# A change to a kernel

A Trainium2 kernel in raw Bass. Each change is traced through the code before it is run; then its result is given, and at the end why.

## The inputs

From the reference program:

~~~python
kernel_name = 'mk_xattn_ffn_d1_seqx_r4_bcf1e5'
~~~

The reference program's inputs, by name, type and shape:

~~~text
x: float32 [16, 256, 512]
ctx_2048: float32 [16, 256, 512]
L0_xattn_time_decay: float32 [512]
L0_xattn_time_first: float32 [512]
L0_ffn_w_up_q: int32 [2048, 512]
L0_ffn_w_up_scale: float32 [2048, 8]
L0_ffn_b_up: float32 [2048]
L0_ffn_w_up_lora_a: float32 [512, 16]
L0_ffn_w_up_lora_b: float32 [16, 2048]
L0_ffn_w_down_q: int32 [512, 2048]
L0_ffn_w_down_scale: float32 [512, 32]
L0_ffn_b_down: float32 [512]
L0_ffn_w_down_lora_a: float32 [2048, 16]
L0_ffn_w_down_lora_b: float32 [16, 512]
~~~

## The kernel

This version passes the check below. Parts that the changes do not touch are left out, as marked.

~~~python
from contextlib import ExitStack
import concourse.bass as bass
from concourse import mybir
F32 = mybir.dt.float32
F32R = mybir.dt.float32r
I32 = mybir.dt.int32
ALU = mybir.AluOpType
ACT = mybir.ActivationFunctionType
P = 128
BATCH = 16
SEQ = 256
D = 512
HID = 2048
RANK = 16
BLOCK = 64
ZERO = 7.5
EPS = 1e-5
PAIR = 2 * SEQ
NPAIR = BATCH * SEQ // PAIR
KT = D // P
HT = HID // P
JT = PAIR // P
NB = D // BLOCK
DB = KT * (P // BLOCK)
# ... lines 25 to 31 stand in the diff
    ot = out.rearrange("(n j p) d -> n j p d", p=P, j=JT)
    vt = ctx_t.rearrange("(c p) (n t) -> n c p t", p=P, t=PAIR)
    with ExitStack() as ctx:
        def sb(name, shape, dt=F32):
            return ctx.enter_context(nc.sbuf_tensor(name, shape, dt))
        def psum(name):
            return ctx.enter_context(nc.psum_tensor(name, [P, 512], F32))
        def sem(name):
            return ctx.enter_context(nc.semaphore(name))
        up_hi = sb("up_hi", [P, KT, HID], F32R)
        up_lo = sb("up_lo", [P, KT, HID], F32R)
        dn_hi = sb("dn_hi", [P, HT, D], F32R)
# ... lines 44 to 50 stand in the diff
        bias_up = sb("bias_up", [P, HT])
        bias_dn = sb("bias_dn", [P, D])
        ident = sb("ident", [P, P])
        par = sb("par", [P, 2, KT])
        base = sb("base", [P, KT])
        half = sb("half", [P, JT])
        eps = sb("eps", [P, JT])
        expo = sb("expo", [P, 3, KT])
        omega = sb("omega", [P, KT])
        alpha = sb("alpha", [P, KT])
        beta = sb("beta", [P, KT])
        xin = sb("xin", [P, JT, D])
        mix = sb("mix", [P, JT, D])
        res = sb("res", [P, JT, D])
        rows_raw = res[0:LORA_ROWS, 0, :]
# ... lines 66 to 81 left out
        n_hi = sb("n_hi", [P, KT, PAIR], F32R)
        n_lo = sb("n_lo", [P, KT, PAIR], F32R)
# ... lines 84 to 86 left out
        turn = [psum("turn0"), psum("turn1")]
        y1 = [psum("y1_0"), psum("y1_1")]
        acc = [psum(f"acc{t}") for t in range(JT)]
        par_in = sem("par_in")
        lora_in = sem("lora_in")
        bias_up_in = sem("bias_up_in")
# ... lines 93 to 99 stand in the diff
        v_in = [sem(f"v_in{s}") for s in range(2)]
        stored = [sem(f"stored{j}") for j in range(JT)]
        const_set = sem("const_set")
        id_zero = sem("id_zero")
        id_done = sem("id_done")
        par_step = sem("par_step")
        par_done = sem("par_done")
        rows_hi = sem("rows_hi")
        rows_lo = sem("rows_lo")
        rows_done = sem("rows_done")
# ... lines 110 to 115 stand in the diff
        wlo_done = sem("wlo_done")
        bn1_done = sem("bn1_done")
        mv1_done = sem("mv1_done")
        stats_there = sem("stats_there")
        ln1_step = sem("ln1_step")
# ... lines 121 to 127 left out
        den_done = sem("den_done")
# ... lines 129 to 131 left out
        wkv_done = sem("wkv_done")
        yt_done = sem("yt_done")
        x1_done = sem("x1_done")
# ... lines 135 to 140 left out
        nhi_done = sem("nhi_done")
        nlo_done = sem("nlo_done")
        up_done = sem("up_done")
        relu_done = sem("relu_done")
        hhi_done = sem("hhi_done")
        hlo_done = sem("hlo_done")
        down_done = sem("down_done")
# ... lines 148 to 165 stand in the diff
                sp.dma_start(xin[:, j, :], xt[q, j]).then_inc(x_in[j], 16)
            def load_v(q, c):
                sp.dma_start(vin[:, c % 2, :], vt[q, c]).then_inc(v_in[c % 2], 16)
            for j in range(JT):
                load_mix(0, j)
            sp.dma_start(par[:, 0, :], decay).then_inc(par_in, 16)
            sp.dma_start(par[:, 1, :], first).then_inc(par_in, 16)
# ... lines 173 to 188 stand in the diff
                    sp.wait_ge(nt_done, KT * q)
                    for j in range(JT):
                        load_mix(q, j)
                    sp.wait_ge(kv_done, KT * q)
                    load_v(q, 0)
                    load_v(q, 1)
                if not is_first:
                    for j in range(JT):
                        sp.wait_ge(out_done, JT * p - JT + j + 1)
# ... lines 198 to 219 stand in the diff
            pair(NPAIR - 1, False, True)
            for j in range(JT):
                sp.wait_ge(out_done, JT * (NPAIR - 1) + j + 1)
                sp.dma_start(ot[NPAIR - 1, j], res[:, j, :]).then_inc(stored[j], 16)
            for j in range(JT):
                sp.wait_ge(stored[j], 16 * NPAIR)
        @block.gpsimd
        def _(pool):
            nc.gpsimd.memset(ident[:], 0.0).then_inc(id_zero, 1)
            nc.gpsimd.memset(base[:], 2.718281828459045).then_inc(const_set, 1)
            nc.gpsimd.memset(half[:], -0.5).then_inc(const_set, 1)
            nc.gpsimd.memset(eps[:], EPS).then_inc(const_set, 1)
# ... lines 232 to 248 stand in the diff
                nc.gpsimd.tensor_scalar(neg1[:], mv1[:, :, 0], -1.0, None, ALU.mult).then_inc(ln1_step, 1)
                pool.wait_ge(ln1_step, 3 * q + 2)
                nc.gpsimd.tensor_tensor(rstd1[:], var1[:], half[:], ALU.pow).then_inc(ln1_step, 1)
                pool.wait_ge(ln1_step, 3 * q + 3)
                nc.gpsimd.tensor_tensor(shift1[:], neg1[:], rstd1[:], ALU.mult).then_inc(ln1_done, 1)
            def ln2(q):
                pool.wait_ge(mv2_done, JT * q + JT)
                nc.gpsimd.tensor_tensor(var2[:], mv2[:, :, 1], eps[:], ALU.add).then_inc(ln2_step, 1)
                pool.wait_ge(ln2_step, q + 1)
                nc.gpsimd.tensor_tensor(rstd2[:], var2[:], half[:], ALU.pow).then_inc(ln2_done, 1)
            def wkv(q, c):
                pool.wait_ge(num_done, KT * q + c + 1)
                y = mix[:, :, c * P:(c + 1) * P]
                nc.gpsimd.tensor_tensor(y, y, den[:].rearrange("p (j t) -> p j t", t=P),
                                        ALU.mult).then_inc(wkv_done, 1)
            def residual(p, j, is_first):
                if not is_first:
                    pool.wait_ge(stored[j], 16 * p)
                nc.gpsimd.tensor_tensor(res[:, j, :], xin[:, j, :], bias_dn[:], ALU.add).then_inc(res_done, 1)
            def hidden_lo(p, i, is_first):
                pool.wait_ge(hhi_done, HT * p + i + 1)
                if not is_first or i >= 2:
                    pool.wait_ge(down_done, HT * p + i - 1)
                nc.gpsimd.tensor_tensor(h_lo[:, i % 2, :], relu[:], h_hi[:, i % 2, :].bitcast(F32),
                                        ALU.subtract).then_inc(hlo_done, 1)
            def weight_lo(n):
                i = n // 2
                pool.wait_ge(whi_done, n + 1)
                if n % 2 == 0:
                    cut = slice(i * P, (i + 1) * P)
                    nc.gpsimd.tensor_tensor(up_lo[:, :, cut], wq_up[:, i % 2, :].rearrange("p (k h) -> p k h", h=P),
                                            up_hi[:, :, cut].bitcast(F32), ALU.subtract).then_inc(wlo_done, 1)
# ... lines 281 to 303 stand in the diff
                    if is_last:
                        continue
                    q = p + 1
                    if i == 0:
                        ln1(q)
                    if i in (4, 5, 7, 8):
                        wkv(q, (4, 5, 7, 8).index(i))
                    if i == 12:
                        ln2(q)
            pair(0, True, False)
            with pool.Fori(1, NPAIR - 1) as p:
                pair(p, False, False)
# ... lines 316 to 326 stand in the diff
                                         ACT.Copy).then_inc(whi_done, 1)
                else:
                    nc.scalar.activation(dn_hi[:, i, :], full, ACT.Copy).then_inc(whi_done, 1)
            def exp_k(q, j):
                nc.scalar.activation(mix[:, j, :], mix[:, j, :], ACT.Exp, bias=shift1[:, j:j + 1],
                                     scale=rstd1[:, j:j + 1]).then_inc(e_done, 1)
            def exp_scaled(q, c, is_first, bank):
                act.wait_ge(et_done, KT * q + c + 1)
                if not is_first or c >= 1:
                    act.wait_ge(pastb_done, 3 * (KT * q + c))
                nc.scalar.activation(ea[:], bank[:], ACT.Copy, scale=alpha[:, c:c + 1]).then_inc(ea_done, 1)
            def kv_scaled(q, c, is_first):
                act.wait_ge(kv_done, KT * q + c + 1)
# ... lines 340 to 348 stand in the diff
                    act.wait_ge(hlo_done, HT * p + i)
                nc.scalar.activation(relu[:], y1[i % 2][:], ACT.Relu, bias=bias_up[:, i:i + 1]).then_inc(relu_done, 1)
                if not is_first or i >= 2:
                    act.wait_ge(down_done, HT * p + i - 1)
                act.wait_ge(relu_done, HT * p + i + 1)
                nc.scalar.activation(h_hi[:, i % 2, :], relu[:], ACT.Copy).then_inc(hhi_done, 1)
# ... lines 355 to 377 stand in the diff
                    if i in (1, 2):
                        act.wait_ge(ln1_done, q + 1)
                        exp_k(q, 2 * (i - 1))
                        exp_k(q, 2 * (i - 1) + 1)
                    if 4 <= i < 4 + KT:
                        kv_scaled(q, i - 4, False)
                    if 3 <= i < 3 + KT:
# ... lines 385 to 408 stand in the diff
                nc.vector.tensor_copy(rows[:], rows_raw).then_inc(rows_hi, 1)
                dve.wait_ge(rows_hi, 1)
                for a in (0, LORA_DN):
                    nc.vector.tensor_tensor(rows[a:a + 2 * RANK, :], rows_raw[a:a + 2 * RANK, :],
                                            rows[a:a + 2 * RANK, :].bitcast(F32), ALU.subtract).then_inc(rows_lo, 1)
                dve.wait_ge(rows_lo, 2)
# ... lines 415 to 432 stand in the diff
                    nc.vector.bn_stats(st1[:, j, :], mix[:, j, :]).then_inc(bn1_done, 1)
                dve.wait_ge(bn1_done, JT * q + JT)
                dve.sem_inc(stats_there, 1)
                for j in range(JT):
                    nc.vector.bn_aggr(mv1[:, j, :], st1[:, j, :]).then_inc(mv1_done, 1)
            def scan(state, step, c, done):
                for s in range(2):
                    a = s * SEQ
                    nc.vector.tensor_tensor_scan(state[:, a + 1:a + SEQ],
                                                 omega[:, c:c + 1].broadcast_to([P, SEQ - 1]),
                                                 step[:, a:a + SEQ - 1], 0.0, ALU.mult, ALU.add).then_inc(done, 1)
                nc.vector.tensor_copy(state[:, 0:PAIR:SEQ], step[:, 0:PAIR:SEQ]).then_inc(done, 1)
            def denominator(q, c, is_first, e_t):
                done = KT * q + c
                dve.wait_ge(ea_done, done + 1)
                dve.wait_ge(v_in[c % 2], 32 * q + 16 * (c // 2 + 1))
                if not is_first or c >= 1:
                    dve.wait_ge(num_done, done)
                nc.vector.tensor_tensor(kv[:], e_t[:], vin[:, c % 2, :], ALU.mult).then_inc(kv_done, 1)
                scan(past, ea, c, pastb_done)
                if not is_first or c >= 1:
                    dve.wait_ge(wkv_done, done)
                dve.wait_ge(pastb_done, 3 * done + 3)
                nc.vector.scalar_tensor_tensor(out=den[:], in0=e_t[:], scalar=beta[:, c:c + 1], in1=past[:],
                                               op0=ALU.mult, op1=ALU.add).then_inc(den_done, 1)
                dve.wait_ge(den_done, done + 1)
                nc.vector.reciprocal(den[:], den[:]).then_inc(rec_done, 1)
            def numerator(q, c):
# ... lines 461 to 464 left out
                nc.vector.scalar_tensor_tensor(out=mix[:, :, c * P:(c + 1) * P],
                                               in0=kv[:].rearrange("p (j t) -> p j t", t=P),
                                               scalar=beta[:, c:c + 1],
                                               in1=past[:].rearrange("p (j t) -> p j t", t=P),
                                               op0=ALU.mult, op1=ALU.add).then_inc(num_done, 1)
            def add_x(q, j, bank):
                dve.wait_ge(x_in[j], 16 * q + 16)
                dve.wait_ge(yt_done, JT * q + j + 1)
                nc.vector.tensor_tensor(xin[:, j, :], bank[:], xin[:, j, :], ALU.add).then_inc(x1_done, 1)
# ... lines 474 to 485 stand in the diff
                dve.sem_inc(stats_there, 1)
                for j in range(JT):
                    nc.vector.bn_aggr(mv2[:, j, :], st2[:, j, :]).then_inc(mv2_done, 1)
                dve.wait_ge(ln2_done, q + 1)
# ... lines 490 to 498 stand in the diff
                if t < JT - 1:
                    dve.wait_ge(acc_done, (JT - 1) * p + t + 1)
                else:
# ... lines 502 to 538 stand in the diff
            with dve.Fori(1, NPAIR - 1) as p:
                pair(p, False, False)
# ... lines 541 to 565 stand in the diff
                for j in range(JT):
                    last = nc.tensor.transpose(bank[:, j * P:(j + 1) * P], mix[:, j, c * P:(c + 1) * P], ident[:])
                last.then_inc(et_done, 1)
            def turn_y(q, j, bank):
# ... lines 570 to 582 stand in the diff
                    pe.wait_ge(nlo_done, KT * p + KT)
                if not is_first or i >= 2:
                    pe.wait_ge(relu_done, HT * p + i - 1)
                if is_first:
                    pe.wait_ge(wlo_done, 2 * i + 1)
                cut = slice(i * P, (i + 1) * P)
                for k in range(KT):
                    nc.tensor.matmul(y1[i % 2][:], up_hi[:, k, cut], n_hi[:, k, :], start=(k == 0), stop=False)
                    nc.tensor.matmul(y1[i % 2][:], up_hi[:, k, cut], n_lo[:, k, :], start=False, stop=False)
                    last = nc.tensor.matmul(y1[i % 2][:], up_lo[:, k, cut], n_hi[:, k, :], start=False,
                                            stop=(k == KT - 1))
                last.then_inc(up_done, 1)
            def down(p, i, is_first):
                pe.wait_ge(hlo_done, HT * p + i + 1)
                if is_first:
                    pe.wait_ge(wlo_done, 2 * i + 2)
                for t in range(JT):
                    if i == 0 and not is_first:
                        pe.wait_ge(out_done, JT * p - JT + t + 1)
                    rows = slice(t * P, (t + 1) * P)
                    hi, lo = h_hi[:, i % 2, rows], h_lo[:, i % 2, rows]
                    nc.tensor.matmul(acc[t][:], hi, dn_hi[:, i, :], start=(i == 0), stop=False)
                    nc.tensor.matmul(acc[t][:], hi, dn_lo[:, i, :], start=False, stop=False)
                    last = nc.tensor.matmul(acc[t][:], lo, dn_hi[:, i, :], start=False, stop=(i == HT - 1))
                    if i == HT - 1 and t < JT - 1:
# ... lines 608 to 643 stand in the diff
                            pe.wait_ge(e_done, JT * q + JT)
                        if is_first and c == 0:
                            pe.wait_ge(nlo_done, KT * q)
                        elif is_first:
                            pe.wait_ge(den_done, KT * q + c)
                        elif c < 2:
                            pe.wait_ge(nlo_done, KT * q - 1 + c)
                        else:
                            pe.wait_ge(den_done, KT * q + c - 1)
                        turn_e(q, c, turn[1] if is_first else turn[c % 2])
                    if not is_last and i in (10, 11):
                        for j in (2 * (i - 10), 2 * (i - 10) + 1):
                            if j == 0:
                                pe.wait_ge(wkv_done, KT * q + KT)
                            if is_first and j == 0:
                                pe.wait_ge(den_done, KT * q + KT)
                            elif is_first:
                                pe.wait_ge(x1_done, JT * q + j)
                            elif j < 2:
                                pe.wait_ge(den_done, KT * q + 3 + j)
                            else:
                                pe.wait_ge(x1_done, JT * q + j - 1)
                            turn_y(q, j, turn[1] if is_first else turn[j % 2])
# ... lines 667 to 674 stand in the diff
                pair(p, False, False)
            pair(NPAIR - 1, False, True)
def kernel(x, ctx_2048, L0_xattn_time_decay, L0_xattn_time_first, L0_ffn_w_up_q, L0_ffn_w_up_scale,
           L0_ffn_b_up, L0_ffn_w_up_lora_a, L0_ffn_w_up_lora_b, L0_ffn_w_down_q, L0_ffn_w_down_scale,
           L0_ffn_b_down, L0_ffn_w_down_lora_a, L0_ffn_w_down_lora_b):
# ... lines 680 to 684 left out
    gap = np.zeros((LORA_DN - LORA, 1), np.float32)
    a_up, b_up_l = np.asarray(L0_ffn_w_up_lora_a), np.asarray(L0_ffn_w_up_lora_b)
    a_dn, b_dn_l = np.asarray(L0_ffn_w_down_lora_a), np.asarray(L0_ffn_w_down_lora_b)
    rows = np.concatenate([a_up.T] * 3 + [gap.repeat(D, 1)] + [b_dn_l] * 3)
    cols = np.concatenate([b_up_l] * 3 + [gap.repeat(HID, 1)] + [a_dn.T] * 3)
    arrays = {
        "x": lay(np.asarray(x).reshape(BATCH * SEQ, D)),
        "ctx_t": lay(np.asarray(ctx_2048).transpose(2, 0, 1).reshape(D, BATCH * SEQ)),
        "decay": lay(np.asarray(L0_xattn_time_decay).reshape(KT, P).T),
        "first": lay(np.asarray(L0_xattn_time_first).reshape(KT, P).T),
        "q_up": lay(np.asarray(L0_ffn_w_up_q).reshape(HT, P, D)),
        "q_dn": lay(np.asarray(L0_ffn_w_down_q).reshape(KT, P, HT, P).transpose(2, 1, 0, 3).reshape(HT, P, D)),
        "w_scales": lay(np.concatenate([
            np.asarray(L0_ffn_w_up_scale).reshape(HT, P, NB),
            np.asarray(L0_ffn_w_down_scale).reshape(KT, P, HT, P // BLOCK).transpose(2, 1, 0, 3).reshape(HT, P, DB),
        ], axis=2)),
        "b_up": lay(np.asarray(L0_ffn_b_up).reshape(HT, P).T),
        "b_dn": lay(np.asarray(L0_ffn_b_down).reshape(1, D)),
        "lora_rows": lay(rows),
        "lora_cols": lay(cols.reshape(LORA_ROWS, HT, P).transpose(1, 0, 2)),
# ... lines 705 to 708 left out
    out = nc.dram_tensor("out", (BATCH * SEQ, D), F32, kind="ExternalOutput").ap()
    build(nc, *args, out)
    done = run_bass_kernel_spmd(nc, [{f"in_{n}": a for n, a in arrays.items()}], core_ids=[0])
    return done.results[0]["out"].reshape(BATCH, SEQ, D)
~~~

## The check

Each version is built for the chip and then run in the instruction-level simulator with its race detector on. The run must end, and the outputs must be finite and agree with the reference within bounds. A version can fail by a data race, a semaphore race, a deadlock, NaN or inf, wrong values, a read of memory that it has not written, or a refusal by the build. The simulator fills memory that was never written with NaN and refuses most reads of bytes that still belong to an earlier tile.

## Change 1, to the kernel above

~~~diff
--- before.py
+++ after.py
@@ -25,7 +25,13 @@
 LORA = 3 * RANK
 LORA_DN = 64
 LORA_ROWS = LORA_DN + LORA
-AHEAD = 2
+EARLY = 14
+BY_DVE = 4
+def weight_tiles(step):
+    n = EARLY + step + min(max(step - 9, 0), 3)
+    if 9 <= step < 12:
+        return [n], [n + 1]
+    return [], [n] if n < 2 * HT else []
 BN = 6
 def build(nc, x, ctx_t, decay, first, q_up, q_dn, w_scales, b_up, b_dn, lora_rows, lora_cols, out):
     xt = x.rearrange("(n j p) d -> n j p d", p=P, j=JT)
@@ -44,7 +50,7 @@
         dn_lo = sb("dn_lo", [P, HT, D], F32R)
         wq_up = sb("wq_up", [P, 2, D])
         wq_dn = sb("wq_dn", [P, 2, D])
-        scales = sb("scales", [P, 2, NB + DB])
+        scales = sb("scales", [P, 4, NB + DB])
         rows = sb("rows", [LORA_ROWS, D], F32R)
         cols_raw = sb("cols_raw", [LORA_ROWS, 2, P])
         cols = sb("cols", [LORA_ROWS, 2, P], F32R)
@@ -93,7 +99,7 @@
         bias_dn_in = sem("bias_dn_in")
         qup_in = [sem(f"qup_in{s}") for s in range(2)]
         qdn_in = [sem(f"qdn_in{s}") for s in range(2)]
-        scale_in = [sem(f"scale_in{s}") for s in range(2)]
+        scale_in = [sem(f"scale_in{s}") for s in range(4)]
         col_in = [sem(f"col_in{s}") for s in range(2)]
         x_mix = [sem(f"x_mix{j}") for j in range(JT)]
         x_in = [sem(f"x_in{j}") for j in range(JT)]
@@ -110,6 +116,8 @@
         cols_hi = sem("cols_hi")
         cols_done = sem("cols_done")
         deq_done = sem("deq_done")
+        centred = sem("centred")
+        pool_deq_done = sem("pool_deq_done")
         wt_done = sem("wt_done")
         full_done = sem("full_done")
         whi_done = sem("whi_done")
@@ -148,18 +156,22 @@
         acc_done = sem("acc_done")
         res_done = sem("res_done")
         out_done = sem("out_done")
-        prep = [(y1[0], y1[1]), (acc[0], acc[1])]
+        n_bank0 = [turn[0], turn[1], acc[0], acc[1]]
+        def weight_bank(n):
+            return y1[n % 2] if n < EARLY else turn[0]
         block = ctx.enter_context(nc.Block())
         @block.sync
         def _(sp):
-            def load_weights(i):
-                if i >= 2:
-                    sp.wait_ge(wlo_done, 2 * (i - 1))
-                    sp.wait_ge(cols_done, 2 * (i - 1))
-                sp.dma_start(scales[:, i % 2, :], w_scales[i]).then_inc(scale_in[i % 2], 16)
-                sp.dma_start(wq_up[:, i % 2, :].bitcast(I32), q_up[i]).then_inc(qup_in[i % 2], 16)
-                sp.dma_start(wq_dn[:, i % 2, :].bitcast(I32), q_dn[i]).then_inc(qdn_in[i % 2], 16)
-                sp.dma_start(cols_raw[:, i % 2, :], lora_cols[i]).then_inc(col_in[i % 2], 16)
+            def load_weights(n):
+                i = n // 2
+                if n >= 4:
+                    sp.wait_ge(wlo_done, n - 3)
+                if n % 2 == 0:
+                    sp.dma_start(scales[:, i % 4, :], w_scales[i]).then_inc(scale_in[i % 4], 16)
+                    sp.dma_start(wq_up[:, i % 2, :].bitcast(I32), q_up[i]).then_inc(qup_in[i % 2], 16)
+                else:
+                    sp.dma_start(wq_dn[:, i % 2, :].bitcast(I32), q_dn[i]).then_inc(qdn_in[i % 2], 16)
+                    sp.dma_start(cols_raw[:, i % 2, :], lora_cols[i]).then_inc(col_in[i % 2], 16)
             def load_mix(q, j):
                 sp.dma_start(mix[:, j, :], xt[q, j]).then_inc(x_mix[j], 16)
             def load_x(q, j):
@@ -173,16 +185,19 @@
             load_v(0, 0)
             load_v(0, 1)
             sp.dma_start(rows_raw, lora_rows).then_inc(lora_in, 16)
-            load_weights(0)
-            load_weights(1)
+            for n in range(4):
+                load_weights(n)
             sp.dma_start(bias_up[:], b_up).then_inc(bias_up_in, 16)
             sp.dma_start(bias_dn[:], b_dn.broadcast_to([P, D])).then_inc(bias_dn_in, 16)
             for j in range(JT):
                 load_x(0, j)
+            for n in range(4, 8):
+                load_weights(n)
             for c in range(2, KT):
                 sp.wait_ge(kv_done, c - 1)
                 load_v(0, c)
-                load_weights(c)
+            for n in range(8, EARLY):
+                load_weights(n)
             def pair(p, is_first, is_last):
                 if not is_last:
                     q = p + 1
@@ -198,22 +213,20 @@
                         sp.dma_start(ot[p - 1, j], res[:, j, :]).then_inc(stored[j], 16)
                 if not is_last:
                     if is_first:
-                        load_weights(AHEAD + 2)
-                        load_weights(AHEAD + 3)
+                        for n in range(EARLY, EARLY + 6):
+                            load_weights(n)
                     for j in range(JT):
                         sp.wait_ge(res_done, JT * p + j + 1)
                         load_x(q, j)
-                        if is_first and j % 2:
-                            load_weights(AHEAD + 4 + j // 2)
                     for c in range(2, KT):
+                        if is_first:
+                            load_weights(EARLY + 2 + 2 * c)
+                            load_weights(EARLY + 3 + 2 * c)
                         sp.wait_ge(kv_done, KT * q + c - 1)
                         load_v(q, c)
-                        if is_first:
-                            load_weights(2 * c + AHEAD + 2)
-                            load_weights(2 * c + AHEAD + 3)
                     if is_first:
-                        for i in range(2 * KT + AHEAD + 2, HT):
-                            load_weights(i)
+                        for n in range(EARLY + 2 + 2 * KT, 2 * HT):
+                            load_weights(n)
             pair(0, True, False)
             with sp.Fori(1, NPAIR - 1) as p:
                 pair(p, False, False)
@@ -232,17 +245,6 @@
             pool.wait_ge(id_zero, 1)
             nc.gpsimd.affine_select(out=ident[:], in_=ident[:], compare_op=ALU.not_equal, fill=1.0, base=0,
                                     pattern=[[-1, P]], channel_multiplier=1).then_inc(id_done, 1)
-            pool.wait_ge(par_in, 32)
-            pool.wait_ge(const_set, 3)
-            nc.gpsimd.tensor_tensor(expo[:, 0, :], base[:], par[:, 0, :], ALU.pow).then_inc(par_step, 1)
-            nc.gpsimd.tensor_scalar(expo[:, 1, :], par[:, 1, :], 0.0, -1.0, ALU.max, ALU.mult).then_inc(par_step, 1)
-            nc.gpsimd.tensor_scalar(expo[:, 2, :], par[:, 1, :], 0.0, None, ALU.min).then_inc(par_step, 1)
-            pool.wait_ge(par_step, 3)
-            nc.gpsimd.tensor_scalar(expo[:, 0, :], expo[:, 0, :], -1.0, None, ALU.mult).then_inc(par_step, 1)
-            nc.gpsimd.tensor_tensor(alpha[:], base[:], expo[:, 1, :], ALU.pow).then_inc(par_done, 1)
-            nc.gpsimd.tensor_tensor(beta[:], base[:], expo[:, 2, :], ALU.pow).then_inc(par_done, 1)
-            pool.wait_ge(par_step, 4)
-            nc.gpsimd.tensor_tensor(omega[:], base[:], expo[:, 0, :], ALU.pow).then_inc(par_done, 1)
             def ln1(q):
                 pool.wait_ge(mv1_done, JT * q + JT)
                 nc.gpsimd.tensor_tensor(var1[:], mv1[:, :, 1], eps[:], ALU.add).then_inc(ln1_step, 1)
@@ -281,23 +283,56 @@
                 else:
                     nc.gpsimd.tensor_tensor(dn_lo[:, i, :], wq_dn[:, i % 2, :], dn_hi[:, i, :].bitcast(F32),
                                             ALU.subtract).then_inc(wlo_done, 1)
+            def weight_scale(n):
+                i = n // 2
+                raw = (wq_dn if n % 2 else wq_up)[:, i % 2, :].rearrange("p (b e) -> p b e", e=BLOCK)
+                scale = scales[:, i % 4, NB:NB + DB, None] if n % 2 else scales[:, i % 4, 0:NB, None]
+                pool.wait_ge(scale_in[i % 4], 16 * (i // 4 + 1))
+                pool.wait_ge(centred, n - BY_DVE + 1)
+                nc.gpsimd.tensor_tensor(raw, raw, scale.broadcast_to([P, D // BLOCK, BLOCK]),
+                                        ALU.mult).then_inc(pool_deq_done, 1)
+            pool.wait_ge(par_in, 32)
+            pool.wait_ge(const_set, 3)
+            nc.gpsimd.tensor_tensor(expo[:, 0, :], base[:], par[:, 0, :], ALU.pow).then_inc(par_step, 1)
             ln1(0)
-            weight_lo(0)
-            weight_lo(1)
+            nc.gpsimd.tensor_scalar(expo[:, 1, :], par[:, 1, :], 0.0, -1.0, ALU.max, ALU.mult).then_inc(par_step, 1)
+            nc.gpsimd.tensor_scalar(expo[:, 2, :], par[:, 1, :], 0.0, None, ALU.min).then_inc(par_step, 1)
+            pool.wait_ge(par_step, 3)
+            nc.gpsimd.tensor_scalar(expo[:, 0, :], expo[:, 0, :], -1.0, None, ALU.mult).then_inc(par_step, 1)
+            nc.gpsimd.tensor_tensor(alpha[:], base[:], expo[:, 1, :], ALU.pow).then_inc(par_done, 1)
+            pool.wait_ge(par_step, 4)
+            nc.gpsimd.tensor_tensor(omega[:], base[:], expo[:, 0, :], ALU.pow).then_inc(par_done, 1)
+            nc.gpsimd.tensor_tensor(beta[:], base[:], expo[:, 2, :], ALU.pow).then_inc(par_done, 1)
+            for n in range(0, 4):
+                weight_lo(n)
             wkv(0, 0)
-            weight_lo(2)
-            weight_lo(3)
-            for c in range(1, KT):
-                wkv(0, c)
+            for n in range(4, 8):
+                weight_scale(n)
+            wkv(0, 1)
+            for n in range(4, 8):
+                weight_lo(n)
+            wkv(0, 2)
+            for n in range(8, 12):
+                weight_scale(n)
+            wkv(0, 3)
+            for n in range(8, 12):
+                weight_lo(n)
             ln2(0)
+            for n in range(12, EARLY):
+                weight_scale(n)
+            for n in range(12, EARLY):
+                weight_lo(n)
             pool.wait_ge(bias_dn_in, 16)
+            pool.wait_ge(rows_done, 2)
+            pool.wait_ge(wt_done, EARLY)
             def pair(p, is_first, is_last):
                 for i in range(HT):
-                    if is_first and i + AHEAD < HT:
-                        weight_lo(2 * (i + AHEAD))
+                    before, behind = weight_tiles(i) if is_first else ([], [])
+                    for n in before:
+                        weight_lo(n)
                     hidden_lo(p, i, is_first)
-                    if is_first and i + AHEAD < HT:
-                        weight_lo(2 * (i + AHEAD) + 1)
+                    for n in behind:
+                        weight_lo(n)
                     if i in (2, 3):
                         residual(p, 2 * (i - 2), is_first)
                         residual(p, 2 * (i - 2) + 1, is_first)
@@ -316,11 +351,16 @@
             pair(NPAIR - 1, False, True)
         @block.scalar
         def _(act):
-            def weight_hi(n, bank):
+            def weight_centre(n):
+                i = n // 2
+                raw = (wq_dn if n % 2 else wq_up)[:, i % 2, :]
+                act.wait_ge((qdn_in if n % 2 else qup_in)[i % 2], 16 * (i // 2 + 1))
+                nc.scalar.activation(raw, raw.bitcast(I32), ACT.Copy, bias=-ZERO).then_inc(centred, 1)
+            def weight_hi(n):
                 i = n // 2
                 full = (wq_dn if n % 2 else wq_up)[:, i % 2, :]
                 act.wait_ge(wt_done, n + 1)
-                nc.scalar.activation(full, bank[:], ACT.Copy).then_inc(full_done, 1)
+                nc.scalar.activation(full, weight_bank(n)[:], ACT.Copy).then_inc(full_done, 1)
                 act.wait_ge(full_done, n + 1)
                 if n % 2 == 0:
                     nc.scalar.activation(up_hi[:, :, i * P:(i + 1) * P], full.rearrange("p (k h) -> p k h", h=P),
@@ -340,9 +380,9 @@
                 if not is_first or c >= 1:
                     act.wait_ge(pasta_done, 3 * (KT * q + c))
                 nc.scalar.activation(kva[:], kv[:], ACT.Copy, scale=alpha[:, c:c + 1]).then_inc(kva_done, 1)
-            def norm_hi(q, k):
+            def norm_hi(q, k, bank):
                 act.wait_ge(nt_done, KT * q + k + 1)
-                nc.scalar.activation(n_hi[:, k, :], turn[k % 2][:], ACT.Copy).then_inc(nhi_done, 1)
+                nc.scalar.activation(n_hi[:, k, :], bank[:], ACT.Copy).then_inc(nhi_done, 1)
             def hidden(p, i, is_first):
                 act.wait_ge(up_done, HT * p + i + 1)
                 if not is_first or i >= 1:
@@ -355,23 +395,46 @@
             act.wait_ge(ln1_done, 1)
             for j in range(JT):
                 exp_k(0, j)
-            act.wait_ge(par_done, 3)
-            for c in range(KT):
-                exp_scaled(0, c, True, turn[c % 2])
-                kv_scaled(0, c, True)
-                if c < AHEAD:
-                    weight_hi(2 * c, prep[c][0])
-                    weight_hi(2 * c + 1, prep[c][1])
+            act.wait_ge(par_done, 1)
+            exp_scaled(0, 0, True, turn[0])
+            kv_scaled(0, 0, True)
+            for n in range(0, 4):
+                weight_hi(n)
+            exp_scaled(0, 1, True, turn[1])
+            weight_centre(4)
+            weight_centre(5)
+            kv_scaled(0, 1, True)
+            weight_centre(6)
+            weight_centre(7)
+            exp_scaled(0, 2, True, turn[0])
+            weight_hi(4)
+            weight_hi(5)
+            kv_scaled(0, 2, True)
+            weight_hi(6)
+            weight_hi(7)
+            exp_scaled(0, 3, True, turn[1])
+            weight_centre(8)
+            weight_centre(9)
+            kv_scaled(0, 3, True)
+            weight_centre(10)
+            weight_centre(11)
+            for n in range(8, 12):
+                weight_hi(n)
+            for n in range(12, EARLY):
+                weight_centre(n)
             for k in range(KT):
-                norm_hi(0, k)
+                norm_hi(0, k, n_bank0[k])
+            for n in range(12, EARLY):
+                weight_hi(n)
             act.wait_ge(bias_up_in, 16)
             def pair(p, is_first, is_last):
                 for i in range(HT):
-                    if is_first and i + AHEAD < HT:
-                        weight_hi(2 * (i + AHEAD), turn[0])
+                    before, behind = weight_tiles(i) if is_first else ([], [])
+                    for n in before:
+                        weight_hi(n)
                     hidden(p, i, is_first)
-                    if is_first and i + AHEAD < HT:
-                        weight_hi(2 * (i + AHEAD) + 1, turn[0])
+                    for n in behind:
+                        weight_hi(n)
                     if is_last:
                         continue
                     q = p + 1
@@ -385,24 +448,21 @@
                         exp_scaled(q, i - 3, False, turn[1] if is_first else turn[(i - 3) % 2])
                 if not is_last:
                     for k in range(KT):
-                        norm_hi(q, k)
+                        norm_hi(q, k, turn[k % 2])
             pair(0, True, False)
             with act.Fori(1, NPAIR - 1) as p:
                 pair(p, False, False)
             pair(NPAIR - 1, False, True)
         @block.vector
         def _(dve):
-            def dequantise(i):
-                up = wq_up[:, i % 2, :].rearrange("p (b e) -> p b e", e=BLOCK)
-                dn = wq_dn[:, i % 2, :].rearrange("p (b e) -> p b e", e=BLOCK)
-                dve.wait_ge(scale_in[i % 2], 16 * (i // 2 + 1))
-                dve.wait_ge(qup_in[i % 2], 16 * (i // 2 + 1))
-                nc.vector.scalar_tensor_tensor(out=up, in0=up.bitcast(I32), scalar=-ZERO,
-                                               in1=scales[:, i % 2, 0:NB, None].broadcast_to([P, NB, BLOCK]),
-                                               op0=ALU.add, op1=ALU.mult).then_inc(deq_done, 1)
-                dve.wait_ge(qdn_in[i % 2], 16 * (i // 2 + 1))
-                nc.vector.scalar_tensor_tensor(out=dn, in0=dn.bitcast(I32), scalar=-ZERO,
-                                               in1=scales[:, i % 2, NB:NB + DB, None].broadcast_to([P, DB, BLOCK]),
+            def dequantise(n):
+                i = n // 2
+                raw = (wq_dn if n % 2 else wq_up)[:, i % 2, :].rearrange("p (b e) -> p b e", e=BLOCK)
+                scale = scales[:, i % 4, NB:NB + DB, None] if n % 2 else scales[:, i % 4, 0:NB, None]
+                dve.wait_ge(scale_in[i % 4], 16 * (i // 4 + 1))
+                dve.wait_ge((qdn_in if n % 2 else qup_in)[i % 2], 16 * (i // 2 + 1))
+                nc.vector.scalar_tensor_tensor(out=raw, in0=raw.bitcast(I32), scalar=-ZERO,
+                                               in1=scale.broadcast_to([P, D // BLOCK, BLOCK]),
                                                op0=ALU.add, op1=ALU.mult).then_inc(deq_done, 1)
             def split_rows():
                 dve.wait_ge(lora_in, 16)
@@ -415,18 +475,21 @@
                 for a in (0, LORA_DN):
                     nc.vector.tensor_copy(rows[a:a + RANK, :], rows_raw[a:a + RANK, :]).then_inc(rows_done, 1)
             def split_cols(i):
+                m = i - EARLY // 2
                 dve.wait_ge(col_in[i % 2], 16 * (i // 2 + 1))
-                if i >= 2:
+                if m >= 2:
                     dve.wait_ge(wt_done, 2 * (i - 1))
                 nc.vector.tensor_copy(cols[:, i % 2, :], cols_raw[:, i % 2, :]).then_inc(cols_hi, 1)
-                dve.wait_ge(cols_hi, i + 1)
+                dve.wait_ge(cols_hi, m + 1)
                 for a in (2 * RANK, LORA_DN + 2 * RANK):
                     nc.vector.tensor_tensor(cols[a:a + RANK, i % 2, :], cols_raw[a:a + RANK, i % 2, :],
                                             cols[a:a + RANK, i % 2, :].bitcast(F32),
                                             ALU.subtract).then_inc(cols_done, 1)
-            def prepare(i):
-                dequantise(i)
-                split_cols(i)
+            def prepare(first, last):
+                for n in range(first, last + 1):
+                    dequantise(n)
+                    if n % 2 == 0:
+                        split_cols(n // 2)
             def stats1(q):
                 for j in range(JT):
                     dve.wait_ge(x_mix[j], 16 * q + 16)
@@ -474,12 +537,12 @@
             def stats2(q, j):
                 dve.wait_ge(x1_done, JT * q + j + 1)
                 nc.vector.bn_stats(st2[:, j, :], xin[:, j, :]).then_inc(bn2_done, 1)
-            def norm(q, banks, last_prepared):
+            def norm(q, banks, prepare_11):
                 for j in (0, 2):
-                    add_x(q, j, banks[0])
-                    add_x(q, j + 1, banks[1])
-                    if j == 0 and last_prepared is not None:
-                        prepare(last_prepared)
+                    add_x(q, j, banks[j])
+                    add_x(q, j + 1, banks[j + 1])
+                    if j == 0 and prepare_11:
+                        prepare(weight_tiles(11)[0][0], weight_tiles(12)[1][0])
                     stats2(q, j)
                     stats2(q, j + 1)
                 dve.wait_ge(bn2_done, JT * q + JT)
@@ -490,9 +553,9 @@
                 for j in range(JT):
                     nc.vector.tensor_scalar(mix[:, j, :], xin[:, j, :], mv2[:, j, 0:1], rstd2[:, j:j + 1],
                                             ALU.subtract, ALU.mult).then_inc(n_done, 1)
-            def norm_lo(q, k):
+            def norm_lo(q, k, bank):
                 dve.wait_ge(nhi_done, KT * q + k + 1)
-                nc.vector.tensor_tensor(n_lo[:, k, :], turn[k % 2][:], n_hi[:, k, :].bitcast(F32),
+                nc.vector.tensor_tensor(n_lo[:, k, :], bank[:], n_hi[:, k, :].bitcast(F32),
                                         ALU.subtract).then_inc(nlo_done, 1)
             def output(p, t):
                 dve.wait_ge(res_done, JT * p + t + 1)
@@ -502,37 +565,39 @@
                     dve.wait_ge(down_done, HT * p + HT)
                 nc.vector.tensor_tensor(res[:, t, :], acc[t][:], res[:, t, :], ALU.add).then_inc(out_done, 1)
             stats1(0)
-            split_rows()
-            for i in range(AHEAD):
-                prepare(i)
+            for n in range(BY_DVE):
+                dequantise(n)
             dve.wait_ge(par_done, 3)
             for c in range(KT):
                 denominator(0, c, True, turn[c % 2])
                 numerator(0, c)
-            prepare(AHEAD)
-            norm(0, turn, AHEAD + 1)
+            norm(0, acc, False)
             for k in range(KT):
-                norm_lo(0, k)
+                norm_lo(0, k, n_bank0[k])
+            split_rows()
             def pair(p, is_first, is_last):
                 if not is_last:
                     q = p + 1
-                    banks = [turn[1], turn[1]] if is_first else turn
+                    banks = [turn[1]] * 4 if is_first else turn * 2
+                    if is_first:
+                        prepare(EARLY, EARLY + 1)
                     stats1(q)
                     if is_first:
-                        prepare(AHEAD + 2)
-                        prepare(AHEAD + 3)
+                        prepare(EARLY + 2, EARLY + 5)
                     for c in range(KT):
-                        denominator(q, c, False, banks[c % 2])
+                        denominator(q, c, False, banks[c])
                         if is_first:
-                            prepare(AHEAD + 4 + 2 * c)
+                            n = EARLY + (6, 7, 9, 11)[c]
+                            prepare(n, n)
                         numerator(q, c)
-                        if is_first:
-                            prepare(AHEAD + 5 + 2 * c)
+                        if is_first and c >= 1:
+                            n = EARLY + (8, 10, 12)[c - 1]
+                            prepare(n, n)
                     if is_first:
-                        prepare(HT - 2)
-                    norm(q, banks, HT - 1 if is_first else None)
+                        prepare(EARLY + 13, EARLY + 13)
+                    norm(q, banks, is_first)
                     for k in range(KT):
-                        norm_lo(q, k)
+                        norm_lo(q, k, turn[k % 2])
                 for t in range(JT):
                     output(p, t)
             pair(0, True, False)
@@ -541,25 +606,37 @@
             pair(NPAIR - 1, False, True)
         @block.tensor
         def _(pe):
-            def weights(n, bank):
-                i = n // 2
+            def weights(n):
+                i, bank = n // 2, weight_bank(n)
                 raw = (wq_dn if n % 2 else wq_up)[:, i % 2, :]
-                pe.wait_ge(deq_done, n + 1)
-                if n > 2 * AHEAD:
+                if n < BY_DVE:
+                    pe.wait_ge(deq_done, n + 1)
+                elif n < EARLY:
+                    pe.wait_ge(pool_deq_done, n - BY_DVE + 1)
+                else:
+                    pe.wait_ge(deq_done, n - EARLY + BY_DVE + 1)
+                if n > EARLY:
                     pe.wait_ge(full_done, n)
-                elif n == 2 * AHEAD:
-                    pe.wait_ge(nlo_done, KT - 1)
+                elif n == EARLY:
+                    pe.wait_ge(nlo_done, 1)
+                elif n >= 2:
+                    pe.wait_ge(full_done, n - 1)
                 for k in range(KT):
                     nc.tensor.matmul(bank[:, k * P:(k + 1) * P], raw[:, k * P:(k + 1) * P], ident[:],
                                      start=(k == 0), stop=False, is_transpose=True, skip_group_check=True)
-                pe.wait_ge(cols_done, 2 * i + 2)
+                if n < EARLY:
+                    pe.wait_ge(col_in[i % 2], 16 * (i // 2 + 1))
+                    a, c, size = rows_raw, cols_raw[:, i % 2, :], RANK
+                else:
+                    pe.wait_ge(cols_done, 2 * (i - EARLY // 2) + 2)
+                    a, c, size = rows, cols[:, i % 2, :], LORA
                 if n % 2 == 0:
                     for k in range(KT):
-                        last = nc.tensor.matmul(bank[:, k * P:(k + 1) * P], rows[0:LORA, k * P:(k + 1) * P],
-                                                cols[0:LORA, i % 2, :], start=False, stop=(k == KT - 1),
+                        last = nc.tensor.matmul(bank[:, k * P:(k + 1) * P], a[0:size, k * P:(k + 1) * P],
+                                                c[0:size, :], start=False, stop=(k == KT - 1),
                                                 skip_group_check=True)
                 else:
-                    last = nc.tensor.matmul(bank[:], cols[LORA_DN:LORA_ROWS, i % 2, :], rows[LORA_DN:LORA_ROWS, :],
+                    last = nc.tensor.matmul(bank[:], c[LORA_DN:LORA_DN + size, :], a[LORA_DN:LORA_DN + size, :],
                                             start=False, stop=True, skip_group_check=True)
                 last.then_inc(wt_done, 1)
             def turn_e(q, c, bank):
@@ -570,13 +647,11 @@
                 for c in range(KT):
                     last = nc.tensor.transpose(bank[:, c * P:(c + 1) * P], mix[:, j, c * P:(c + 1) * P], ident[:])
                 last.then_inc(yt_done, 1)
-            def turn_n(q, k):
+            def turn_n(q, k, bank):
                 if k == 0:
                     pe.wait_ge(n_done, JT * q + JT)
-                if k >= 2:
-                    pe.wait_ge(nlo_done, KT * q + k - 1)
                 for j in range(JT):
-                    last = nc.tensor.transpose(turn[k % 2][:, j * P:(j + 1) * P], mix[:, j, k * P:(k + 1) * P], ident[:])
+                    last = nc.tensor.transpose(bank[:, j * P:(j + 1) * P], mix[:, j, k * P:(k + 1) * P], ident[:])
                 last.then_inc(nt_done, 1)
             def up(p, i, is_first):
                 if i == 0:
@@ -608,36 +683,53 @@
                         last.then_inc(acc_done, 1)
                 last.then_inc(down_done, 1)
             pe.wait_ge(id_done, 1)
+            def turn_y0(c):
+                pe.wait_ge(wkv_done, c + 1)
+                for j in range(JT):
+                    last = nc.tensor.transpose(acc[j][:, c * P:(c + 1) * P], mix[:, j, c * P:(c + 1) * P], ident[:])
+                    if c == KT - 1:
+                        last.then_inc(yt_done, 1)
+            pe.wait_ge(lora_in, 16)
             pe.wait_ge(e_done, JT)
             turn_e(0, 0, turn[0])
             turn_e(0, 1, turn[1])
-            pe.wait_ge(rows_done, 2)
-            for c in range(AHEAD):
-                weights(2 * c, prep[c][0])
-                weights(2 * c + 1, prep[c][1])
-                pe.wait_ge(den_done, c + 1)
-                turn_e(0, 2 + c, turn[c])
-            pe.wait_ge(wkv_done, KT)
-            for j in range(JT):
-                if j < 2:
-                    pe.wait_ge(den_done, 3 + j)
-                else:
-                    pe.wait_ge(x1_done, j - 1)
-                turn_y(0, j, turn[j % 2])
+            weights(0)
+            weights(1)
+            pe.wait_ge(den_done, 1)
+            turn_e(0, 2, turn[0])
+            weights(2)
+            weights(3)
+            turn_y0(0)
+            pe.wait_ge(den_done, 2)
+            turn_e(0, 3, turn[1])
+            weights(4)
+            weights(5)
+            turn_y0(1)
+            weights(6)
+            weights(7)
+            turn_y0(2)
+            for n in range(8, 12):
+                weights(n)
+            turn_y0(3)
             for k in range(KT):
-                turn_n(0, k)
+                turn_n(0, k, n_bank0[k])
+            for n in range(12, EARLY):
+                weights(n)
+            pe.wait_ge(full_done, EARLY)
             def pair(p, is_first, is_last):
                 q = p + 1
                 for i in range(HT):
                     if i == HT - 1 and not is_last:
                         if is_first:
                             pe.wait_ge(full_done, 2 * HT)
-                        turn_n(q, 0)
-                        turn_n(q, 1)
+                        turn_n(q, 0, turn[0])
+                        turn_n(q, 1, turn[1])
+                    before, behind = weight_tiles(i) if is_first else ([], [])
+                    for n in before:
+                        weights(n)
                     up(p, i, is_first)
-                    if is_first and i + AHEAD < HT:
-                        weights(2 * (i + AHEAD), turn[0])
-                        weights(2 * (i + AHEAD) + 1, turn[0])
+                    for n in behind:
+                        weights(n)
                     if not is_last and 3 <= i < 3 + KT:
                         c = i - 3
                         if c == 0:
@@ -667,8 +759,9 @@
                     if i >= 1:
                         down(p, i - 1, is_first)
                 if not is_last:
-                    turn_n(q, 2)
-                    turn_n(q, 3)
+                    for k in (2, 3):
+                        pe.wait_ge(nlo_done, KT * q + k - 1)
+                        turn_n(q, k, turn[k % 2])
                 down(p, HT - 1, is_first)
             pair(0, True, False)
             with pe.Fori(1, NPAIR - 1) as p:
~~~

### Trace

1. Hunks in order.
 - Constants: `AHEAD` goes; `EARLY = 14`, `BY_DVE = 4` and `weight_tiles(step)` come.
 - `scales` and `scale_in` go from 2 to 4 slots (slot `i % 4`); new semaphores `centred`, `pool_deq_done`; `n_bank0`, `weight_bank`.
 - SP: `load_weights` works per tile n, gated by `wlo_done >= n - 3`; the placement of loads moves.
 - Pool: parameter block reordered around `ln1(0)`; `weight_scale` added; waits on `rows_done` and `wt_done` added; `weight_lo` follows `weight_tiles`.
 - ACT: `weight_centre` added; start-up reordered with `par_done >= 1`; `norm_hi` takes a bank.
 - DVE: `dequantise(n)` per tile, `split_cols` counts from m, `prepare(first, last)`, new calls in `pair` and `norm`.
 - PE: `weights(n)` chooses its bank and its LoRA operands; `turn_y0` added; `turn_n` takes a bank.

2. Schedule by hand. `n = EARLY + step + min(max(step - 9, 0), 3)`. Step 0 gives tile 14 behind, step 8 gives 22. Step 9 gives 23 before and 24 behind, step 10 gives 25 and 26, step 11 gives 27 and 28. Steps 12, 13, 14 give 29, 30, 31, and step 15 gives 32, hence none. PE, ACT and Pool thus handle tiles 14 to 31, 18 tiles. Does `up(0, i)` get tile 2i? Before step 13 tiles to 29 are handed out and 26 is needed; before step 15 tile 31 is out and 30 is needed. This closes.

3. Loads. Tile 4 waits for `wlo_done >= 1`, so slot 0 of `wq_up` has been read by `weight_lo(0)`. Tile 5 waits for 2, which implies `weights(0)` and `weights(1)` finished with `cols_raw[:, 0, :]`. Tile 8 reuses scales slot 0 after `wlo_done >= 5`, later than dequantising 0 and 1. Closed.

4. `weight_centre(4)` waits for `qup_in[0] >= 32`, then runs Copy with bias -7.5 from int32 to fp32 in place. The Trainium skill gives ACTIVATE as scale times input plus bias, with immediates allowed, and lets ScalarE write SBUF. `weight_scale(4)` waits for `centred >= 1` and `scale_in[2] >= 16`, and touches SBUF only. PE waits for `pool_deq_done >= 1`. Closed.

5. Is `par_done >= 1` alpha? Alpha increments first and omega second, both from Pool; alpha is read after `act.wait_ge(par_done, 1)`, while DVE waits for 3 before omega and beta. The counting matches.

6. LoRA for n below 14 reads `rows_raw`, which lies in `res`, and `cols_raw`. PE waits for `lora_in` and `col_in`. The first later write of `res` is Pool's `residual`, behind `pool.wait_ge(rows_done, 2)` and `pool.wait_ge(wt_done, EARLY)`. Closed.

7. Start-up banks. `weights(2)` reuses y1[0] after `full_done >= 1`; `up(0, 0)` reuses it after `full_done >= 14`. `turn_y0` fills acc banks, read by `add_x` after `yt_done`. `turn_n(0, 2)` enters acc[0] after `n_done`, which follows `add_x`. `weights(14)` enters turn[0] after `nlo_done >= 1`. Closed.

8. Start-up progress. ACT `weight_hi(2)` needs `weights(2)`, which follows `den_done >= 1`, and that follows `exp_scaled(0, 0)`, already issued. PE `weights(4)` needs Pool's `weight_scale(4)`, which needs `weight_centre(4)` and load 4, gated by `weight_lo(0)`. Tiles 8 to 13 chain likewise. No cycle.

9. DVE calls in pair 0, tile by tile. `prepare(EARLY, EARLY + 1)` gives 14, 15. `prepare(EARLY + 2, EARLY + 5)` gives 16 to 19. The tuple `(6, 7, 9, 11)` gives 20, 21, 23, 25 and `(8, 10, 12)` gives 22, 24, 26. Then `prepare(EARLY + 13, EARLY + 13)` gives 27. All of 14 to 27 are covered once, in order.

10. Then `norm` with `prepare_11` true: `prepare(weight_tiles(11)[0][0], weight_tiles(12)[1][0])`. By step 2 these are 27 and 29, so the call dequantises 27, 28, 29. Is there a later call for 30 and 31? The call sits under `if j == 0 and prepare_11`, so it runs once, and nothing after it in `norm`, `norm_lo` or `output` calls `prepare`. Tile 27 is dequantised twice and tiles 30 and 31 never.

11. Counts. `deq_done` after the first four is 4; after the first 27 it is 18; the second 27 makes 19, tile 28 makes 20, tile 29 makes 21. PE waits for `n - EARLY + BY_DVE + 1`: 18 for tile 27, 19 for 28, 20 for 29, 21 for 30, 22 for 31.

12. Can execution get that far? The tightest wait is `prepare(26)`, whose `split_cols(13)` needs load 27 and so `wlo_done >= 24`: `weight_lo(23)` at step 9, ahead of `up(0, 9)`, with tile 23 already prepared. `add_x(1, 0)` and `add_x(1, 1)` follow `turn_y` at step 10. So the second dequantise of 27 is reached.

13. That second call writes `wq_dn[:, 1, :]` after the `add_x` of row tile 1. PE's `weights(27)` at step 11 reads the same bytes after `deq_done >= 18`, which the first call already met. No wait on PE between `turn_y` of step 10 and `weights(27)` refers to the second write, and DVE waits on nothing from that read: `scale_in` and `qdn_in` are long since met. This is an unordered write against a read. If it happens to come first, the tile is also scaled twice.

14. Likewise `weights(28)` is released by count 19, which is the second 27, while DVE may still be writing tile 28 in `wq_up[:, 0, :]`. A second unordered pair.

15. At step 13 `weights(30)` passes at 21 (tile 29). Its transposes read `wq_up[:, 1, :]`, the target of load 30, and only the missing `dequantise(30)` would have waited for that DMA's `qup_in[1]`. Another unordered read. PE then stops at `cols_done`: 2 * (15 - 7) + 2 = 18 needed, while splits 7 to 14 give 16. That hang is certain, but lies after the races.

16. Ranking. The race on tile 27's slot comes first, around step 11, then tile 28's slot, then the undequantised tile 30 against its DMA, and only then the stop on `cols_done`. With the race detector on, the expected report is a data race on the `wq_up`/`wq_dn` slots; the hang is the alternative should the detector credit PE with the later counts.

Verdict before the run: it fails with a data race (chance of passing: 2 in 100).

### Result

The version failed with a data race.

~~~text
RaceCondition: Single-core race (core 0)
WRITE(wq_dn) without proper synchronization with prior op READ(wq_dn) which is PE instruction #502, but this WRITE is only synchronized with PE instructions through #489.
Prior Instruction I-2567 :  PE Matmult wait:S[full_done]>=27 out=[dt.float32@turn0_set:[[512, 128], [1, 128]]] in=[dt.float32@ident_set:[[128, 128], [1, 128]], dt.float32@wq_dn_set+512:[[1024, 128], [1, 128]]] start_tensor_calc=True stop_tensor_calc=False is_transpose=True tile_size=(128, 128) tile_position=(0, 0) 
Current Instruction I-1647 : DVE TensorScalarPtr wait:S[qdn_in1]>=112 out=[dt.float32@wq_dn_set+512:[[1024, 128], [1, 512]]] in=[dt.int32@wq_dn_set+512:[[1024, 128], [1, 512]], -7.5, dt.float32@scales_set+24:[[64, 128], [1, 8], [0, 64]]] op0=AluOpType.add reverse0=False op1=AluOpType.mult reverse1=False apply_transpose=False is_tensor_scalar_addr=False is_scalar_tensor_tensor=True is_tensor_tensor_scan=False negate_second_output=False  update:S[deq_done]++1
~~~

## Trying a fix

Steps 10 and 13: DVE I-1647 is the second dequantise of tile 27; PE I-2567, waiting for `full_done` 27, is its transpose. The WRITE is ordered only through PE #489, not #502. The repair must make the call inside `norm` cover tiles 28 to 31 exactly once.

~~~diff
--- before.py
+++ after.py
@@ -543,5 +543,5 @@
                     add_x(q, j + 1, banks[j + 1])
                     if j == 0 and prepare_11:
-                        prepare(weight_tiles(11)[0][0], weight_tiles(12)[1][0])
+                        prepare(weight_tiles(11)[1][0], weight_tiles(14)[1][0])
                     stats2(q, j)
                     stats2(q, j + 1)
~~~

Counts then close: `deq_done` reaches 22 and `cols_done` 18. The new risk is deadlock, since `add_x(1, 2)` now waits behind tile 31. Load 31 needs `wlo_done` 28 and `split_cols(15)` needs `wt_done` 28; both come from tile 27, handled before `up(0, 11)`, ahead of the `turn_y` that needs `x1_done` 7. No cycle appears. Wrong values or a later race hidden so far remain possible. Chance of passing: 90 in 100.

The patched version passed the check.

The pass bears out the new range: tiles 28 to 31 are each prepared once, the hang at `cols_done` is gone, and the feared deadlock did not occur. It does not show safety on a chip, where the patched version was not run. This cures the fault and adds no wait line; the calls for tiles 30 and 31 bring the waits on their own loads, and the split for tile 30 its wait on `wt_done`. Four tiles instead of three now stand ahead of `stats2` and of `add_x(1, 2)`. No other printed place shows the slip.

## Why change 1 failed

The deciding rule, that a write must be ordered with an earlier read of the same bytes, comes from the message. A consumer's wait that an earlier increment has already met gives no order to a later repeat of the producer.

Before the change each tile was dequantised once, after its own load, and from `i = 2` on, where a slot is first reused, that load waited for `wlo_done`, so the previous reads of the slot were over.

The change would also be unsafe on a chip (not run): the Trainium skill's overview calls unsynced concurrent access to the same memory a real hazard.

The trace in hindsight. The forecast before the first run was right, and by the real cause. Step 10 decided it, with step 13 supplying the unordered pair. Recounted: `deq_done` 18 for tile 27, 16 against 18 on `cols_done`, and the tile list 14 to 27 all hold. One detail of step 13 is false: "the tile is also scaled twice". The second pass reads `raw.bitcast(I32)`, so it takes fp32 bit patterns as integers, and the result is not the tile times the scale squared. The result settles that the race on tile 27 is reported first. The races on tiles 28 and 30 and the later hang did not show in a run. In the patched version each count of `deq_done`, up to 22, stands for its own tile, and `cols_done` reaches 18.

To carry over. When per-tile work is redistributed over several call sites, expand every range to a list and check that each tile appears exactly once. A counting semaphore such as `deq_done` accepts a repeated in-place write as progress and releases its consumer one tile early.
